# A change to a kernel

A Trainium2 kernel in raw Bass. Each change is traced through the code before it is run; then its result is given, and at the end why.

## The inputs

The reference program's inputs, by name, type and shape:

~~~text
x: float32 [12500, 128]
src: int32 [200000]
dst: int32 [200000]
edge_attr_64: float32 [200000, 64]
L0_gnn_W1: float32 [256, 128]
L0_gnn_b1: float32 [128]
L0_gnn_W2: float32 [128, 1]
L0_gnn_b2: float32 [1]
L0_gnn_Wl: float32 [128, 128]
L0_gnn_bl: float32 [128]
L1_gnn_W1: float32 [320, 128]
L1_gnn_b1: float32 [128]
L1_gnn_ln_g: float32 [128]
L1_gnn_ln_b: float32 [128]
L1_gnn_W2: float32 [128, 128]
L1_gnn_b2: float32 [128]
L1_gnn_gate_w: float32 [64, 1]
L1_gnn_gate_b: float32 [1]
L1_gnn_W_ih: float32 [384, 128]
L1_gnn_b_ih: float32 [384]
L1_gnn_W_hh: float32 [384, 128]
L1_gnn_b_hh: float32 [384]
~~~

## The kernel

This version passes the check below. Parts that the changes do not touch are left out, as marked.

~~~python
from contextlib import ExitStack, contextmanager
import concourse.bass as bass
from concourse import mybir
from concourse.alu_op_type import AluOpType as ALU
ACT = mybir.ActivationFunctionType
F32 = mybir.dt.float32
BF16 = mybir.dt.bfloat16
I32 = mybir.dt.int32
I16 = mybir.dt.int16
P = 128
N = 12500
E = 200000
D = 128
DE = 64
# ... lines 15 to 18 left out
STEPS = BLOCKS * P
G = 8
R = 4
GROUPS = STEPS // G
# ... lines 23 to 33 left out
        ap, engines=(engine,), min_val=0, max_val=most,
# ... lines 35 to 39 left out
    def sem(name):
        held.append(nc.alloc_semaphore(name))
        return held[-1]
# ... lines 43 to 85 left out
def weights_work(nc, s, ins, ctx, turn):
    sb = lambda name, shape, dt: ctx.enter_context(nc.sbuf_tensor(name, shape, dt))
    sem = s.sem
    raw = sb("w1_raw", [P, 4, D], F32)
    total = sb("w1_total", [P, 4], F32)
    mean = sb("w1_mean", [P, 4], F32)
    w2 = sb("w2_raw", [P, D], F32)
    wih, whh = sb("wih_raw", [P, 3, D], F32), sb("whh_raw", [P, 3, D], F32)
# ... lines 94 to 106 left out
    def load(sp):
# ... lines 108 to 114 left out
        sp.dma_start(whh[:, :, :], ins["L1_gnn_W_hh"].rearrange("(j p) d -> p j d", p=P)).then_inc(w_in, 16)
# ... lines 116 to 120 left out
    def store(sp):
# ... lines 122 to 125 left out
        sp.dma_start(s.wfold[:, :], fold[:, :]).then_inc(rows_out, 16)
        sp.dma_start(s.whh[:, :], whhT[:, :]).then_inc(rows_out, 16)
# ... lines 128 to 146 left out
    def centre(dve):
        dve.wait_ge(w_in, 16 * 11)
        dve.reduce_sum(total[:, :], raw[:, :, :], axis=mybir.AxisListType.X).then_inc(chain, 1)
        dve.wait_ge(chain, 1)
        dve.tensor_scalar(mean[:, :], total[:, :], 1.0 / D, None, ALU.mult).then_inc(chain, 1)
# ... lines 152 to 180 left out
def sort_plan():
# ... lines 182 to 197 left out
    plan, total, at = [], 2, 0
    for e in passes:
# ... lines 200 to 202 left out
        total, at = total + adds, left
    return plan
def sorted_at():
    _, before, adds, _, left = sort_plan()[-1]
# ... lines 207 to 214 left out
    for n, (e, before, adds, at, left) in enumerate(sort_plan()):
# ... lines 216 to 248 left out
    for e, before, adds, at, left in sort_plan():
# ... lines 250 to 262 left out
    for e, before, adds, at, left in sort_plan():
# ... lines 264 to 270 left out
def prepare_stage(nc, s, ins):
    with ExitStack() as ctx:
        sb = lambda name, shape, dt: ctx.enter_context(nc.sbuf_tensor(name, shape, dt))
        sem = s.sem
# ... lines 275 to 282 left out
        xT = sb("xT", [P, 2, 2 * P], F32)
# ... lines 284 to 301 left out
        with nc.Block() as block:
            @block.sync
            def _(sp):
# ... lines 305 to 325 left out
                sp.dma_start(s.bx[0:N, D:2 * D], ins["x"][:, :]).then_inc(x_copied, 16)
# ... lines 327 to 363 left out
            def _(act):
                def products(first, end):
                    for i in range(first, end):
                        if i < NG:
# ... lines 368 to 370 left out
                            nc.scalar.copy(xT[:, i % 2, :], xtp[:, i % 2, 0:2]).then_inc(xT_evac, 1)
# ... lines 372 to 440 left out
def regroup_stage(nc, s, ins):
    with ExitStack() as ctx:
        sb = lambda name, shape, dt: ctx.enter_context(nc.sbuf_tensor(name, shape, dt))
        sem = s.sem
# ... lines 445 to 450 left out
        counted, flag_made, edges_in = sem("falls_counted_up"), sem("flag_made"), sem("edges_again")
        numbered, keyed, key_out = sem("numbered"), sem("keyed"), sem("key_out")
# ... lines 453 to 459 left out
        with nc.Block() as block:
            @block.sync
            def _(sp):
                with sp.If(unsorted(sp, mybir.EngineType.SP)):
# ... lines 464 to 473 left out
                    with sp.Fori(0, CHUNKS - 1) as c:
                        sp.dma_start(edge[:, :], s.order[bass.ds(c * P, P), :]).then_inc(edge_in, 16)
                        sp.wait_ge(fetched, c * 32 + 32)
                        sp.sem_inc(go_sp, 1)
                        sp.dma_start(flat[bass.ds(c * P, P), :], key[:, :]).then_inc(moved, 16)
                        sp.dma_start(s.grouped_features[bass.ds(c * P, P), :], features[:, :]).then_inc(moved, 16)
# ... lines 480 to 487 left out
            def _(pool):
                with pool.If(unsorted(pool, mybir.EngineType.Pool)):
                    nc.gpsimd.iota(number[:, :], [[1, EC]], base=BASE, channel_multiplier=EC).then_inc(numbered, 1)
                    pool.wait_ge(key_out, 16)
                    with pool.Fori(0, CHUNKS) as c:
                        pool.wait_ge(edge_in, c * 16 + 16)
                        pool.sem_inc(go_pool, 1)
                        for rows, table in ((key, s.edge_key), (features, ins["edge_attr_64"])):
                            pool.indirect_dma_start(
                                out=rows[:, :], out_offset=None, in_=table[:, :],
                                in_offset=bass.IndirectOffsetOnAxis(ap=edge[:, 0:1], axis=0),
# ... lines 499 to 534 left out
def schedule_stage(nc, s):
    LAYERS = (0, 1)
    OFFSET = 2048
    with ExitStack() as ctx:
        def sb(name, shape, dt):
            return [ctx.enter_context(nc.sbuf_tensor(f"{name}_{l}", shape, dt)) for l in LAYERS]
        def sem(name):
            return [s.sem(f"{name}_{l}") for l in LAYERS]
# ... lines 543 to 549 left out
        before, smaller = sb("before", [TILES, TILES], F32), sb("smaller", [TILES, TILES], F32)
# ... lines 551 to 556 left out
        columns = sb("columns_sb", [P, GROUPS + 2, 2, G], I32)
# ... lines 558 to 568 left out
        counted = ctx.enter_context(nc.psum_tensor("counted", [P, 4, 512], F32))
# ... lines 570 to 580 left out
        chunk_made, tiles_made, made, stored = sem("chunk_made"), sem("tiles_made"), sem("made"), sem("stored")
# ... lines 582 to 589 left out
        rows_in = [[s.sem(f"rows_in{l}_{n}") for n in range(len(quads))] for l in LAYERS]
        with nc.Block() as block:
            @block.sync
            def _(sp):
# ... lines 594 to 608 left out
                def columns_out(l):
                    sp.wait_ge(made[l], 2 * len(quads) + 1)
                    sp.dma_start(s.columns[l][:, :, :, :], columns[l][:, :, :, :]).then_inc(stored[l], 16)
# ... lines 612 to 625 left out
            def _(pool):
                for l, keys in enumerate((s.keys0, s.keys1)):
                    pool.wait_ge(chunk_made[l], 1)
                    for b in range(BLOCKS):
                        pool.indirect_dma_start(
# ... lines 631 to 636 stand in the diff
                    pe.wait_ge(ended_made[l], 1)
                    for side_of in range(2):
                        for j in range(BLOCKS):
                            last = nc.tensor.matmul(few[l][0:TILES, side_of:side_of + 1],
                                                    ended[l][:, j, 1 - side_of:1 - side_of + TILES],
# ... lines 642 to 662 left out
                def count_steps(l):
                    if l:
                        pe.wait_ge(made[0], 2 * len(quads) + 1)
# ... lines 666 to 669 left out
                def turn_keys(l, quad):
                    b, e = quads[quad]
                    n = l * len(quads) + quad
                    pe.wait_ge(rows_in[l][quad], 16 * (e - b))
# ... lines 674 to 696 left out
            def _(dve):
# ... lines 698 to 701 left out
                for l in LAYERS:
                    dve.memset(ended[l][:, :, 0:1], 0.0)
                    dve.memset(columns[l][:, 0:2, 1, :], 0)
                    dve.memset(columns[l][:, GROUPS:GROUPS + 2, :, :], 0).then_inc(made[l], 1)
# ... lines 706 to 776 left out
                def place_tiles(l):
# ... lines 778 to 803 left out
                    dve.reduce_max(most[l][:, :, :], mids[l][:, :, :], axis=mybir.AxisListType.X).then_inc(sides[l], 1)
# ... lines 805 to 807 left out
                def split_keys(l, quad):
# ... lines 809 to 821 left out
                    dve.tensor_scalar(columns[l][:, groups, 0, :],
                                      stepkey[l].bitcast(I32)[:, cut].rearrange("p (g k) -> p g k", k=G), LOW, None,
                                      ALU.bitwise_and).then_inc(made[l], 1)
# ... lines 825 to 830 left out
                    dve.wait_ge(made[l], 1)
                    behind = slice(groups.start + 1 + l, groups.stop + 1 + l)
                    dve.scalar_tensor_tensor(
                        columns[l].bitcast(F32)[:, behind, 1, :],
                        counted[:, quad, 0:(e - b) * P].rearrange("p (g k) -> p g k", k=G), -float(P),
                        side[l][:, cut].rearrange("p (g k) -> p g k", k=G), ALU.mult, ALU.add).then_inc(made[l], 1)
# ... lines 837 to 856 left out
START0, START1 = 19, 18
# ... lines 858 to 861 left out
def loop_slots(engine, steps, nodes, last):
# ... lines 863 to 880 left out
    for g in range(GROUPS, last + 1):
        steps(g, g % R, g // R)
        nodes(g, g % R, g // R)
def most_tiles(g, most):
    if isinstance(g, int):
        return 0 if g < THREE else 3 if g < TWO else 2
    return most
def pair_at(start, q, o, phase):
# ... lines 889 to 891 left out
    if isinstance(i, int) and not 0 <= i < PAIRS:
        return None
    return i
def later(i, n):
    return not isinstance(i, int) or i >= n
def has(g, back):
    return not isinstance(g, int) or 0 <= g - back < GROUPS
def used(g, n):
    return not isinstance(g, int) or g >= n
def layer0_stage(nc, s, ins):
    W = D + 1
    LAST = START0 + 4 * (PAIRS - 1) + 15
    with ExitStack() as ctx:
        sb = lambda name, shape, dt: ctx.enter_context(nc.sbuf_tensor(name, shape, dt))
        ps = lambda name, shape, dt: ctx.enter_context(nc.psum_tensor(name, shape, dt))
# ... lines 907 to 913 stand in the diff
        off, off_made = sb("off", [P, G * P], F32), sem("off_made")
        logit = sb("logit", [P, 2, G], F32)
        sig = sb("sig", [P, 2, G], F32)
        mask = sb("mask", [P, 2, G], F32)
# ... lines 918 to 920 left out
        pre = ps("pre", [P, G, D], F32)
        out = ps("scattered", [P, 3, 512], F32)
        fixed = ps("fixed", [P, 2, D], F32)
        lane, weight = fixed[:, 0, :], fixed[:, 1, :]
        fixed_made = sem("fixed_made")
        slot = [(k // 3, (k % 3) * W) for k in range(G)]
        w_in, zeroed, steps_in = sem("w2_in"), sem("zeroed"), sem("steps_in")
        cols_in = [sem(f"cols_in{q}") for q in range(R)]
        spread_in = [sem(f"spread_in{q}") for q in range(R)]
        rows_in = [sem(f"bx_in{q}") for q in range(R)]
        hotT_made, pre_made, pre_used, dotted = sem("hotT_made"), sem("pre_made"), sem("pre_used"), sem("dotted")
        sig_made, mask_made, hotw_made = sem("sig_made"), sem("mask_made"), sem("hotw_made")
        scattered, added = sem("scattered_up"), sem("added")
        issue, act_go, sp_go, dve_go = sem("issue"), sem("act_go"), sem("sp_go"), sem("dve_go")
        tile_order = sb("order_row", [1, TILES], I16)
        step_rows = sb("step_rows0", [2, STEPS], I16)
        tile_of, in_bank = step_rows[0:1, :], step_rows[1:2, :]
        few_tiles = sb("few_tiles0", [1, 3 * GROUPS], I16)
        acc = s.acc
        wl, bias = sb("wl", [P, D], F32), sb("bias_rows", [P, 2, D], F32)
# ... lines 941 to 959 left out
        def tile_pair(engine, i):
            if isinstance(i, int) and i == PAIRS - 1:
                return load_values(nc, engine, tile_order[0:1, 2 * i:2 * i + 1], TILES - 2) + (TILES - 1,)
            return load_values(nc, engine, tile_order[0:1, bass.ds(i * 2, 2)], TILES - 2)
        with nc.Block() as block:
            @block.sync
            def _(sp):
                def load_cols(g, q):
                    sp.dma_start(cols[q][:, :, :].rearrange("p a k -> p (a k)"),
                                 s.columns[0].rearrange("p g a k -> p (g a k)")[:, bass.ds(g * (2 * G), 2 * G)]
                                 ).then_inc(cols_in[q], 16)
                def load_spread(g, q):
                    row = s.place_rows[0].rearrange("s e -> (s e)").rearrange("(a n) -> a n", a=1)
                    sp.dma_start(spread[q][:, :], row[:, bass.ds(g * (G * P), G * P)].to_broadcast([P, G * P])
                                 ).then_inc(spread_in[q], 16)
                def rows_of(table, tile, last_one):
                    if last_one:
                        return table[(TILES - 1) * P:N, :]
                    return table[bass.ds(tile * P, P), :]
                def load_x(i, there, done, padded):
                    tiles = tile_pair(mybir.EngineType.SP, i)
                    for t in range(2):
                        last_one = isinstance(i, int) and i == PAIRS - 1 and t == 1
# ... lines 983 to 985 left out
                        sp.dma_start(there[rows, t, :], rows_of(ins["x"], tiles[t], last_one)).then_inc(done, 16)
                def store_tiles(i, table, made, done):
                    tiles = tile_pair(mybir.EngineType.SP, i)
                    for t in range(2):
                        tile = tiles[t] * P
                        there = table[tile:tile + P, :] if isinstance(tile, int) else table[bass.ds(tile, P), :]
                        sp.dma_start(there, made[:, t, :]).then_inc(done, 16)
# ... lines 993 to 1006 left out
                sp.dma_start(bias[:, :, :].rearrange("p a d -> p (a d)"),
                             s.plain_rows[:, 0:2 * D].to_broadcast([P, 2 * D])).then_inc(w_in, 16)
                next1 = s.layer1
                for there, table in ((next1.tile_of, s.tile_of[1]), (next1.edge_of, s.edge_of),
                                     (next1.tile_order[:, :], s.tile_order[1]), (next1.in_bank, s.place_in_bank[1]),
                                     (next1.few_tiles[:, :], s.few_tiles[1])):
                    sp.dma_start(there, table[:, :]).then_inc(next1.steps_in, 16)
# ... lines 1014 to 1018 left out
                for side in range(2):
                    there = slice(side * DE, (side + 1) * DE)
                    sp.dma_start(next1.w1e2[there, side, 0:D], s.w1e[:, :]).then_inc(next1.w_in, 16)
                    sp.dma_start(next1.w1e2[there, side, D:W], ins["L1_gnn_gate_w"]).then_inc(next1.w_in, 16)
                sp.dma_start(next1.wfold[:, :], s.wfold[:, :]).then_inc(next1.w_in, 16)
                sp.dma_start(next1.whh[:, :], s.whh[:, :]).then_inc(next1.w_in, 16)
                sp.dma_start(next1.bias[:, :], s.row_parts[:, 4 * D:8 * D]).then_inc(next1.w_in, 16)
                sp.dma_start(next1.fold_row[:, :],
                             s.plain_rows[:, 2 * D:6 * D].to_broadcast([P, 4 * D])).then_inc(next1.w_in, 16)
                sp.wait_ge(steps_in, 64)
                def steps(g, q, o, early=False, most=0):
                    if used(g, R) and (has(g, 0) or has(g, 1)):
                        sp.wait_ge(rows_in[q], o * (16 * G))
                        sp.sem_inc(sp_go, 1)
                        if used(g, R + 1):
                            sp.wait_ge(hotw_made, (o - 1) * (2 * R) + 2 * q)
                            sp.sem_inc(sp_go, 1)
                        load_cols(g, q)
# ... lines 1037 to 1040 left out
                def nodes(g, q, o):
                    i = pair_at(START0, q, o, 2)
                    if i is not None:
                        if later(i, 1):
# ... lines 1045 to 1048 left out
                    if i is not None:
                        if later(i, 1):
# ... lines 1051 to 1073 left out
            def _(pool):
                for q in range(R):
                    nc.gpsimd.memset(bx[q][:, :, 2 * D:2 * D + 1], 1.0).then_inc(zeroed, 1)
                def gather(q):
                    for k in range(G):
                        pool.indirect_dma_start(
# ... lines 1080 to 1086 stand in the diff
                    for q in range(R):
                        pool.wait_ge(cols_in[q], o * 16 + 16)
                        pool.wait_ge(scattered, (o - 1) * (3 * R) + 3 * q + 3)
                        pool.sem_inc(issue, 1)
                        gather(q)
# ... lines 1092 to 1096 left out
            def _(pe):
# ... lines 1098 to 1100 left out
                def steps(g, q, o, early=False, most=0):
                    if has(g, 0):
                        par = q % 2
                        tiles = load_values(nc, mybir.EngineType.PE, tile_of[0:1, bass.ds(g * G, G)], TILES - 1)
                    folds = most_tiles(g - 1, most) if has(g, 1) else 0
                    if folds:
                        places = load_values(nc, mybir.EngineType.PE, in_bank[0:1, bass.ds((g - 1) * G, G)], 2 * W)
                    if has(g, 0):
                        pe.wait_ge(hotT_made, g + 1)
                        for half in range(2):
                            if used(g, 1):
                                pe.wait_ge(pre_used, g * 2 + half - 1)
                            for k in range(4 * half, 4 * half + 4):
                                last = nc.tensor.matmul(pre[:, k, :], hotT[par][:, k * P:(k + 1) * P],
                                                        s.near[:, bass.ds(tiles[k], 1), :], start=True, stop=True)
                            last.then_inc(pre_made, 1)
                    if folds:
                        v = (q - 1) % R
                        pe.wait_ge(added, max(g - 2, THREE) * G if isinstance(g, int) else g * G - 2 * G)
                        for k in range(G):
                            if k % 4 == 0:
                                pe.wait_ge(hotw_made, g * 2 + k // 4 - 1)
                            there = out[:, v % 2, 0:W] if k == 0 else out[:, v % 2, bass.ds(places[k], W)]
                            last = nc.tensor.matmul(there, hotw[v % 2][:, k, :], bx[v][:, k, D:D + W],
                                                    start=(k == 0), stop=(k == G - 1))
                        last.then_inc(scattered, 3)
                    elif has(g, 1):
                        v = (q - 1) % R
                        for k in range(G):
                            bank, at = slot[k]
# ... lines 1131 to 1134 left out
                            last = nc.tensor.matmul(out[:, bank, at:at + W], hotw[v % 2][:, k, :],
                                                    bx[v][:, k, D:D + W], start=True, stop=True)
                            if k in (2, 5, 7):
                                last.then_inc(scattered, 1)
                def nodes(g, q, o):
                    i = pair_at(START0, q, o, 2)
                    if i is not None:
                        pe.wait_ge(mixed_made, i + 1)
                        if later(i, 1):
# ... lines 1144 to 1171 left out
            def _(act):
# ... lines 1173 to 1175 left out
                def steps(g, q, o, early=False, most=0):
                    par, other = q % 2, 1 - q % 2
                    if has(g, 0):
# ... lines 1179 to 1182 left out
                        nc.scalar.activation(off[:, :], spread[q][:, :], ACT.Square,
                                             bias=s.minus_part[:, 0:1]).then_inc(off_made, 1)
# ... lines 1185 to 1190 left out
                    if has(g, 1):
# ... lines 1192 to 1195 left out
                        nc.scalar.activation(sig[:, other, :], logit[:, other, :], ACT.Sigmoid,
                                             bias=b2[:, 0:1]).then_inc(sig_made, 1)
# ... lines 1198 to 1201 left out
                        nc.scalar.activation(mask[:, other, :], sig[:, other, :], ACT.Identity,
                                             bias=tiny[:, 0:1]).then_inc(mask_made, 1)
                def nodes(g, q, o):
# ... lines 1205 to 1224 left out
                    if i is not None:
# ... lines 1226 to 1229 left out
                        nc.scalar.activation(std[:, :], mv[:, :, 1], ACT.Sqrt,
                                             bias=eps[:, 0:1]).then_inc(std_made, 1)
# ... lines 1232 to 1248 left out
            def _(dve):
# ... lines 1250 to 1252 left out
                dve.memset(acc[:, :, 0:W], 0.0).then_inc(zeroed, 1)
# ... lines 1254 to 1259 left out
                def steps(g, q, o, early=False, most=0):
                    par, other = q % 2, 1 - q % 2
                    v = (q - 1) % R
                    if has(g, 1):
                        dve.wait_ge(rows_in[v], o * (16 * G) + (0 if q == 0 else 16 * G))
                        if used(g, 2):
                            dve.wait_ge(dotted, g - 1)
                        for half in range(2):
                            dve.wait_ge(pre_made, g * 2 + half - 1)
                            cut = slice(4 * half, 4 * half + 4)
                            dve.tensor_tensor(h[:, cut, :], pre[:, cut, :], bx[v][:, cut, 0:D],
                                              ALU.add).then_inc(pre_used, 1)
                        if used(g, 3):
                            dve.wait_ge(sig_made, g - 2)
                        for half in range(2):
                            dve.wait_ge(pre_used, g * 2 + half - 1)
# ... lines 1276 to 1281 left out
                    if folds:
# ... lines 1283 to 1286 left out
                        for place, tile in zip((0, 2 * W, W), tiles):
                            there = acc[:, bass.ds(tile, 1), 0:W]
                            dve.tensor_tensor(there, there, out[:, q % 2:q % 2 + 1, place:place + W],
                                              ALU.add).then_inc(added, G // 2 if folds == 2 else 2 if place == W else 3)
                    elif adds:
                        tiles = load_values(nc, mybir.EngineType.DVE, tile_of[0:1, bass.ds((g - 2) * G, G)], TILES - 1)
                    if has(g, 1):
                        dve.wait_ge(cols_in[q], o * 16 + 16)
                        dve.wait_ge(mask_made, g)
                    for k in range(G):
                        if adds:
                            bank, at = slot[k]
                            if at == 0:
                                dve.wait_ge(scattered, g * 3 + bank - 5)
                            if used(g, 3) or k:
                                dve.wait_ge(added, g * G - 2 * G + k)
                            there = acc[:, bass.ds(tiles[k], 1), 0:W]
# ... lines 1304 to 1312 left out
                def nodes(g, q, o):
                    i = pair_at(START0, q, o, 5)
                    if i is not None:
# ... lines 1316 to 1319 left out
                        dve.tensor_tensor(y[:, :, :], y_ps.rearrange("p (t d) -> p t d", t=2),
                                          bias[:, 0:1, :].to_broadcast([P, 2, D]), ALU.add).then_inc(y_read, 1)
# ... lines 1322 to 1355 left out
                    if j is not None:
# ... lines 1357 to 1360 left out
                        dve.tensor_tensor(c[:, :, :], cd_ps[:, :, 0:D],
                                          bias[:, 1:2, :].to_broadcast([P, 2, D]), ALU.add).then_inc(c_made, 1)
                    if i is not None:
                        dve.wait_ge(rstd_made, i + 1)
                        if later(i, 1):
# ... lines 1366 to 1373 left out
                    if i is not None:
                        tiles = tile_pair(mybir.EngineType.DVE, i)
                        dve.wait_ge(added, min(g - 1, GROUPS) * G if isinstance(g, int) else g * G - G)
                        if later(i, 1):
# ... lines 1378 to 1380 left out
                        for t in range(2):
                            last = dve.tensor_copy(sums[:, t:t + 1, :], acc[:, bass.ds(tiles[t], 1), D:W])
# ... lines 1383 to 1395 left out
def layer1_early(nc, late):
    early = Shared()
    sb = lambda name, shape, dt: late.enter_context(nc.sbuf_tensor(name, shape, dt))
    sem = lambda name: late.enter_context(nc.semaphore(name))
    rows = sb("step_rows1", [3, STEPS], I16)
    early.tile_of, early.edge_of, early.in_bank = rows[0:1, :], rows[1:2, :], rows[2:3, :]
    early.few_tiles, early.tile_order = sb("few_tiles1", [1, 3 * GROUPS], I16), sb("order_row1", [1, TILES], I16)
    early.w1e2 = sb("w1e2", [P, 2, D + 1], F32)
    early.ln_g, early.neg_b, early.gb = (sb(n, [P, w], F32) for n, w in (("ln_g", D), ("neg_b", D), ("neg_gate_b", 1)))
    early.wfold, early.whh = sb("wfold_sb", [P, 3 * D], F32), sb("whh_sb", [P, 3 * D], F32)
    early.bias, early.fold_row = sb("gru_bias", [3, 4 * D], BF16), sb("fold_row", [P, 4 * D], F32)
    early.steps_in, early.w_in, early.clear = sem("steps1_in"), sem("w1_in"), sem("w1_clear")
    return early
def layer1_stage(nc, s, ins, result):
    W = D + 1
    LAST = START1 + 4 * (PAIRS - 1) + 17
    with ExitStack() as ctx:
        sb = lambda name, shape, dt: ctx.enter_context(nc.sbuf_tensor(name, shape, dt))
        ps = lambda name, shape, dt: ctx.enter_context(nc.psum_tensor(name, shape, dt))
        sem = s.sem
        early = s.layer1
        tile_of, edge_of, in_bank = early.tile_of, early.edge_of, early.in_bank
# ... lines 1418 to 1424 stand in the diff
        w1e2 = early.w1e2
        hotw = [sb(f"hotw1_{i}", [P, G, P], F32) for i in range(2)]
        h = [sb(f"h1_{i}", [P, G, W], F32) for i in range(2)]
        z = [sb(f"z{i}", [P, G, W], F32) for i in range(2)]
# ... lines 1429 to 1434 left out
        pre = ps("pre1", [P, 3, 512], F32)
        out = ps("scattered1", [P, 3, 512], F32)
        w_in, zeroed, steps_in, negated = early.w_in, sem("zeroed1"), early.steps_in, sem("negated")
        cols_in = [sem(f"cols1_in{q}") for q in range(R)]
        spread_in = [sem(f"spread1_in{q}") for q in range(2)]
        rows_in = [sem(f"c_in{q}") for q in range(R)]
        ef_in = [sem(f"ef_in{q}") for q in range(R)]
        hotT_made, ef_turned, efT_made = sem("hotT1_made"), sem("ef_turned"), sem("efT_made")
        pre_made, pre_used, gate_read = sem("pre1_made"), sem("pre1_used"), sem("gate_read")
# ... lines 1444 to 1451 left out
        slot = [(k // 3, (k % 3) * W) for k in range(G)]
        thirds = ((0, 3), (3, 6), (6, 8))
        wfold, whh, bias, fold_row = early.wfold, early.whh, early.bias, early.fold_row
        ones = sb("ones_three", [3, P], BF16)
        sums, aggT, xT = ([sb(f"{n}{t}", [P, P], F32) for t in range(2)] for n in ("sums", "aggT", "xT"))
        gru_in = sb("gru_in", [P, 2, 4 * D], F32)
# ... lines 1458 to 1462 left out
        gru = ps("gru", [P, 4 * D], F32)
# ... lines 1464 to 1472 left out
        def one_tile(engine, i, t):
            if isinstance(i, int) and i == PAIRS - 1 and t == 1:
                return TILES - 1
            r = i * 2 + t
            return load_values(nc, engine, tile_order[0:1, bass.ds(r, 1)], TILES - 2)[0]
        def tile_at(start, q, o, phase):
            for t in range(2):
                i = pair_at(start, q, o, phase + 2 * t)
# ... lines 1481 to 1486 stand in the diff
                def load_cols(g, q):
                    sp.dma_start(cols[q][:, :, :].rearrange("p a k -> p (a k)"),
                                 s.columns[1].rearrange("p g a k -> p (g a k)")[:, bass.ds(g * (2 * G), 2 * G)]
                                 ).then_inc(cols_in[q], 16)
                def load_spread(g, q):
                    row = s.place_rows[1].rearrange("s e -> (s e)").rearrange("(a n) -> a n", a=1)
                    sp.dma_start(spread[q % 2][:, :], row[:, bass.ds(g * (G * P), G * P)].to_broadcast([P, G * P])
# ... lines 1494 to 1499 left out
                def load_features(g, q, features):
                    edges = load_values(nc, mybir.EngineType.SP, edge_of[0:1, bass.ds(g * G, G)], (E - P) // 64)
                    for k in range(G):
                        sp.dma_start(ef[q][:, k, :],
                                     features[bass.ds(edges[k] * 64, P), :]).then_inc(ef_in[q], 16)
                def rows_at(table, tile):
                    return table[tile * P:tile * P + P, :] if isinstance(tile, int) else table[bass.ds(tile * P, P), :]
                def nodes(g, q, o):
                    i, t = tile_at(START1, q, o, 2)
                    if i is not None:
                        tile = one_tile(mybir.EngineType.SP, i, t)
                        if later(i, 1):
                            sp.wait_ge(gru_made, i * 2 + t - 1)
                            sp.sem_inc(sp_go, 1)
                        sp.dma_start(xT[t][:, :], rows_at(s.x1T, tile)).then_inc(xT_in[t], 16)
                    i = pair_at(START1, q, o, 8)
                    if i is not None:
                        tiles = [one_tile(mybir.EngineType.SP, i, t) for t in range(2)]
                        if later(i, 1):
# ... lines 1519 to 1522 left out
                    i = pair_at(START1, q, o, 17)
                    if i is not None:
# ... lines 1525 to 1527 left out
                        for t in range(2):
                            if isinstance(tiles[t], int):
# ... lines 1530 to 1533 left out
                def load_all(features):
# ... lines 1535 to 1539 left out
                    def steps(g, q, o, early=False, most=0):
                        if used(g, R) and (has(g, 0) or has(g, 2)):
                            sp.wait_ge(rows_in[q], o * (16 * G))
# ... lines 1543 to 1562 left out
            def _(pool):
                for i in range(2):
                    nc.gpsimd.memset(z[i][:, :, D:W], 1.0).then_inc(zeroed, 1)
                for q in range(R):
                    nc.gpsimd.memset(crows[q][:, :, D:W], 0.0).then_inc(zeroed, 1)
                def gather(q):
                    for k in range(G):
                        pool.indirect_dma_start(
                            out=crows[q][:, k, 0:D], out_offset=None, in_=s.c[:, :],
                            in_offset=bass.IndirectOffsetOnAxis(ap=cols[q][:, 0, k:k + 1], axis=0),
                        ).then_inc(rows_in[q], 16)
                for q in range(R):
                    pool.wait_ge(cols_in[q], 16)
                    gather(q)
                with pool.Fori(1, BODIES) as o:
                    for q in range(R):
                        pool.wait_ge(cols_in[q], o * 16 + 16)
                        pool.wait_ge(pre_used, (o - 1) * (3 * R) + 3 * q + 3)
# ... lines 1581 to 1583 left out
            def _(pe):
# ... lines 1585 to 1588 left out
                def turn_sums(q, o):
                    i, t = tile_at(START1, q, o, 2)
                    if i is not None:
                        pe.wait_ge(sums_made, i * 2 + t + 1)
                        pe.wait_ge(efT_made, min(o * R + q + 1, GROUPS) if isinstance(o, int) else o * R + q + 1)
                        nc.tensor.transpose(efT_ps[:, 0, :], sums[t][:, :], s.ident_f[:, :]).then_inc(T_made, 1)
                def steps(g, q, o, early=False, most=0):
                    if has(g, 0):
# ... lines 1597 to 1599 left out
                        i, t = tile_at(START1, (q - 1) % R, o - (1 if q == 0 else 0), 2)
# ... lines 1601 to 1607 left out
                    if has(g, 1):
                        par = (q - 1) % 2
                        tiles = load_values(nc, mybir.EngineType.PE, tile_of[0:1, bass.ds((g - 1) * G, G)], TILES - 1)
                        pe.wait_ge(efT_made, g)
                        pe.wait_ge(hotT_made, g)
                        for b, (first, end) in enumerate(thirds):
                            if used(g, 2):
                                pe.wait_ge(pre_used, g * 3 + b - 5)
                            for k in range(first, end):
                                at = slot[k][1]
                                nc.tensor.matmul(pre[:, b, at:at + W], efT[par][:, k // 2, :],
                                                 w1e2[:, k % 2, :], start=True, stop=False)
                                last = nc.tensor.matmul(pre[:, b, at:at + D], hotT[par][:, k * P:(k + 1) * P],
                                                        s.near[:, bass.ds(tiles[k], 1), :], start=False, stop=True)
                            last.then_inc(pre_made, 1)
                    folds = most_tiles(g - 3, most) if has(g, 3) else 0
                    if folds:
                        places = load_values(nc, mybir.EngineType.PE, in_bank[0:1, bass.ds((g - 3) * G, G)], 2 * W)
                    if not early:
                        turn_sums(q, o)
                    if folds:
                        par = (q - 3) % 2
                        pe.wait_ge(added, max(g - 4, THREE) * G + 1 if isinstance(g, int) else g * G - 4 * G + 1)
                        for k in range(G):
# ... lines 1632 to 1634 left out
                            there = out[:, par, 0:W] if k == 0 else out[:, par, bass.ds(places[k], W)]
                            last = nc.tensor.matmul(there, hotw[par][:, k, :], z[par][:, k, :],
                                                    start=(k == 0), stop=(k == G - 1))
                        last.then_inc(scattered, 3)
                    elif has(g, 3):
                        par = (q - 3) % 2
                        for k in range(G):
# ... lines 1642 to 1644 left out
                            bank, at = slot[k]
                            if used(g, 4) and at == 0:
                                pe.wait_ge(added, (g - 4) * G + min(k + 3, G) + 1)
                            last = nc.tensor.matmul(out[:, bank, at:at + W], hotw[par][:, k, :], z[par][:, k, :],
                                                    start=True, stop=True)
                            if k in (2, 5, 7):
                                last.then_inc(scattered, 1)
                def nodes(g, q, o):
                    i, t = tile_at(START1, q, o, 3)
# ... lines 1654 to 1665 stand in the diff
            def _(act):
                act.preload_act_table_set("natural_log_exp_and_others")
                act.wait_ge(negated, 2)
                act.wait_ge(steps_in, 80)
                def steps(g, q, o, early=False, most=0):
                    par, other = q % 2, 1 - q % 2
                    if has(g, 0):
                        act.wait_ge(ef_turned, g + 1)
                        if used(g, 2):
                            act.wait_ge(pre_used, g * 3 - 3)
# ... lines 1676 to 1681 left out
                        nc.scalar.activation(off[:, :], spread[q % 2][:, :], ACT.Square,
                                             bias=s.minus_part[:, 0:1]).then_inc(off_made, 1)
                        act.wait_ge(off_made, g + 1)
                        act.sem_inc(act_go, 1)
                        nc.scalar.activation(hotT[par][:, :], off[:, :], ACT.Relu, bias=s.one[:, 0:1],
                                             scale=-1.0).then_inc(hotT_made, 1)
                    if has(g, 1):
                        act.wait_ge(pre_used, g * 3)
# ... lines 1690 to 1692 left out
                        nc.scalar.activation(eg[:, other, :], h[other][:, :, D], ACT.Exp,
                                             bias=gb[:, 0:1], scale=-1.0).then_inc(gate_read, 1)
                    i, t = tile_at(START1, q, o, 2)
                    if i is not None and not early:
                        act.wait_ge(T_made, i * 2 + t + 1)
                        if later(i, 1):
                            act.wait_ge(gru_made, i * 2 + t - 1)
                        act.sem_inc(act_go, 1)
                        nc.scalar.copy(aggT[t][:, :], efT_ps[:, 0, :]).then_inc(T_evac, 1)
                    if has(g, 1):
# ... lines 1703 to 1712 left out
                        nc.scalar.activation(lnv[:, other, :], ss[:, other, :], ACT.Ln, bias=eps[:, 0:1],
# ... lines 1714 to 1720 left out
                def nodes(g, q, o):
                    i, t = tile_at(START1, q, o, 1)
                    if i is not None:
                        tile = one_tile(mybir.EngineType.Activation, i, t)
                        act.wait_ge(added, min(g - 3, GROUPS) * G + 1 if isinstance(g, int) else g * G - 3 * G + 1)
# ... lines 1726 to 1728 left out
                        there = acc[:, tile:tile + 1, 0:D] if isinstance(tile, int) else acc[:, bass.ds(tile, 1), 0:D]
                        nc.scalar.copy(sums[t][:, :], there).then_inc(sums_made, 1)
                    i = pair_at(START1, q, o, 7)
                    if i is not None:
# ... lines 1733 to 1737 left out
                        nc.scalar.activation(rz[:, :, :], gru_in[:, :, 0:2 * D], ACT.Sigmoid).then_inc(gates_up, 1)
# ... lines 1739 to 1748 left out
                    if i is not None:
# ... lines 1750 to 1753 left out
                        nc.scalar.activation(g_lnv[:, :], mv[:, :, 1], ACT.Ln, bias=eps[:, 0:1]).then_inc(g_ln_made, 1)
# ... lines 1755 to 1761 left out
            def _(dve):
                dve.memset(eps[:, :], 1e-5)
                dve.memset(ones[:, :], 1.0).then_inc(ones_made, 1)
                dve.memset(acc[:, :, 0:W], 0.0).then_inc(added, 1)
# ... lines 1766 to 1775 left out
                def steps(g, q, o, early=False, most=0):
# ... lines 1777 to 1785 left out
                    if has(g, 1):
                        p1 = (q - 1) % R
                        dve.wait_ge(rows_in[p1], o * (16 * G) + (0 if q == 0 else 16 * G))
# ... lines 1789 to 1792 left out
                        for b, (first, end) in enumerate(thirds):
                            dve.wait_ge(pre_made, g * 3 + b - 2)
                            made = pre[:, b, 0:(end - first) * W].rearrange("p (k d) -> p k d", d=W)
                            dve.tensor_tensor(h[other][:, first:end, :], made, crows[p1][:, first:end, :],
                                              ALU.add).then_inc(pre_used, 1)
# ... lines 1798 to 1806 left out
                    for k in range(G):
# ... lines 1808 to 1812 left out
                        if adds:
                            bank, at = slot[k]
                            if at == 0:
                                dve.wait_ge(scattered, g * 3 + bank - 8)
# ... lines 1817 to 1825 left out
                    if has(g, 2):
                        dve.wait_ge(cols_in[q], o * 16 + 16)
# ... lines 1828 to 1835 left out
                    if folds:
                        dve.wait_ge(scattered, (g - 2) * 3)
                        dve.wait_ge(added, (g - 3) * G + 1)
                        for first, tile in zip((0, 2 * W, W), tiles):
                            place = acc[:, bass.ds(tile, 1), 0:W]
                            dve.tensor_tensor(place, place, out[:, par1:par1 + 1, first:first + W],
                                              ALU.add).then_inc(added, G // 2 if folds == 2 else 2 if first == W else 3)
# ... lines 1843 to 1849 left out
                def nodes(g, q, o):
                    i = pair_at(START1, q, o, 12)
                    if i is not None:
                        dve.wait_ge(new_made, i + 1)
                        if later(i, 1):
# ... lines 1855 to 1870 left out
                    i = pair_at(START1, q, o, 8)
                    if i is not None:
                        dve.wait_ge(gates_up, i + 1)
                        dve.wait_ge(xb_in, i * 32 + 32)
                        if later(i, 1):
# ... lines 1876 to 1878 left out
                        dve.tensor_tensor(t1[:, :, :], rz[:, :, 0:D], gru_in[:, :, 3 * D:4 * D],
# ... lines 1880 to 1884 left out
                        dve.tensor_tensor(t2[:, :, :], t1[:, :, :], gru_in[:, :, 2 * D:3 * D],
# ... lines 1886 to 1888 left out
                    i, t = tile_at(START1, q, o, 4)
                    if i is not None:
                        tile = one_tile(mybir.EngineType.DVE, i, t)
                        dve.wait_ge(gru_made, i * 2 + t + 1)
                        if later(i, 1):
                            dve.wait_ge(t2_made, i)
# ... lines 1895 to 1901 stand in the diff
                        dve.wait_ge(g_rstd_made, i + 1)
                        if later(i, 1):
                            dve.wait_ge(o_out, i * 32)
                        dve.sem_inc(dve_go, 1)
                        for t in range(2):
# ... lines 1907 to 1913 left out
def program(nc, ins, out):
    with ExitStack() as ctx:
        s = Shared()
        sb = lambda name, shape, dt: ctx.enter_context(nc.sbuf_tensor(name, shape, dt))
        sem = lambda name: ctx.enter_context(nc.semaphore(name))
# ... lines 1919 to 1923 left out
        s.few_tiles = [nc.dram_tensor(f"few_tiles_row{l}", (1, 3 * GROUPS), I16).ap() for l in range(2)]
        s.tile_order = [nc.dram_tensor(f"tile_order{l}", (1, TILES), I16).ap() for l in range(2)]
        s.edge_of = nc.dram_tensor("edge_of", (1, STEPS), I16).ap()
        s.columns = [nc.dram_tensor(f"columns{l}", (P, GROUPS + 2, 2, G), I32).ap() for l in range(2)]
# ... lines 1928 to 1933 left out
        s.order = nc.dram_tensor("order", (KEYROWS * P, 1), I32).ap()
        s.grouped_features = nc.dram_tensor("grouped_features", (E, DE), F32).ap()
        s.bx = nc.dram_tensor("bx", (N, 2 * D), F32).ap()
        s.x1 = nc.dram_tensor("x1", (TILES * P, D), F32).ap()
        s.x1T = nc.dram_tensor("x1_turned", (TILES * P, P), F32).ap()
        s.c = nc.dram_tensor("c", (TILES * P, D), F32).ap()
        s.near = sb("near", [P, TILES, D], F32)
        s.w1cd, s.w1e = sb("w1cd", [P, 2 * D], F32), sb("w1e", [DE, D], F32)
# ... lines 1942 to 1947 stand in the diff
            s.lane_i, s.part_i = brief("lane_i", [P, P], I32), brief("part_i", [P, P], I32)
            s.lane_f, s.part_f = brief("lane_f", [P, P], F32), brief("part_f", [P, P], F32)
            s.ones_b = brief("ones_b", [P, P], BF16)
            s.src_i, s.dst_i, s.edges_in = brief("src_i", [P, EC], I32), brief("dst_i", [P, EC], I32), s.sem("edges_in")
# ... lines 1952 to 1959 left out
        with ExitStack() as late:
            s.acc = late.enter_context(nc.sbuf_tensor("acc", [P, TILES + 2, D + 1], F32))
# ... lines 1962 to 1981 left out
~~~

## The check

Each version is built for the chip and then run in the instruction-level simulator with its race detector on. The run must end, and the outputs must be finite and agree with the reference within bounds. A version can fail by a data race, a semaphore race, a deadlock, NaN or inf, wrong values, a read of memory that it has not written, or a refusal by the build. The simulator fills memory that was never written with NaN and refuses most reads of bytes that still belong to an earlier tile.

## Change 1, to the kernel above

~~~diff
--- before.py
+++ after.py
@@ -631,6 +631,12 @@
                             out=rows[l][:, b, :], out_offset=None, in_=keys[:, :],
                             in_offset=bass.IndirectOffsetOnAxis(ap=chunk_of[l][:, b:b + 1], axis=0),
                         ).then_inc(rows_in[l][b // 4], 16)
+                pool.wait_ge(made[0], 2)
+                for k in range(G):
+                    pool.indirect_dma_start(
+                        out=s.first_rows[:, k, 0:2 * D], out_offset=None, in_=s.bx[:, :],
+                        in_offset=bass.IndirectOffsetOnAxis(ap=columns[0][:, 0, 0, k:k + 1], axis=0),
+                    ).then_inc(s.first_in, 16)
             @block.tensor
             def _(pe):
                 def count(l):
@@ -907,7 +913,7 @@
         sem = s.sem
         cols = [sb(f"cols{q}", [P, 2, G], I32) for q in range(R)]
         spread = [sb(f"spread{q}", [P, G * P], BF16) for q in range(R)]
-        bx = [sb(f"bxrows{q}", [P, G, 2 * D + 1], F32) for q in range(R)]
+        bx = [s.first_rows] + [sb(f"bxrows{q}", [P, G, 2 * D + 1], F32) for q in range(1, R)]
         hotT = [sb(f"hotT{i}", [P, G * P], F32) for i in range(2)]
         hotw = [sb(f"hotw{i}", [P, G, P], F32) for i in range(2)]
         h = sb("h", [P, G, D], F32)
@@ -1080,7 +1086,9 @@
                             out=bx[q][:, k, 0:2 * D], out_offset=None, in_=s.bx[:, :],
                             in_offset=bass.IndirectOffsetOnAxis(ap=cols[q][:, 0, k:k + 1], axis=0),
                         ).then_inc(rows_in[q], 16)
-                for q in range(R):
+                pool.wait_ge(s.first_in, 16 * G)
+                pool.sem_inc(rows_in[0], 16 * G)
+                for q in range(1, R):
                     pool.wait_ge(cols_in[q], 16)
                     gather(q)
                 with pool.Fori(1, BODIES) as o:
@@ -1418,7 +1426,8 @@
         few_tiles, tile_order = early.few_tiles, early.tile_order
         cols = [sb(f"cols1_{q}", [P, 2, G], I32) for q in range(R)]
         spread = [sb(f"spread1_{q}", [P, G * P], BF16) for q in range(2)]
-        crows = [sb(f"crows{q}", [P, G, W], F32) for q in range(R)]
+        again = s.first_rows[:, :, :].rearrange("p k d -> p (k d)")[:, 0:G * W].rearrange("p (k d) -> p k d", d=W)
+        crows = [again] + [sb(f"crows{q}", [P, G, W], F32) for q in range(1, R)]
         ef = [sb(f"ef{q}", [P, G, DE], F32) for q in range(R)]
         hotT = [sb(f"hotT1_{i}", [P, G * P], F32) for i in range(2)]
         efT = [sb(f"efT{i}", [P, G // 2, P], F32) for i in range(2)]
@@ -1481,6 +1490,10 @@
                 if i is not None:
                     return i, t
             return None, 0
+        def gru_bank(i, t):
+            if not isinstance(i, int) or START1 + 4 * i + 3 + 2 * t <= GROUPS + 1:
+                return 0
+            return 1 + (i * 2 + t) % 3
         with nc.Block() as block:
             @block.sync
             def _(sp):
@@ -1654,12 +1667,16 @@
                     if i is not None:
                         pe.wait_ge(xT_in[t], i * 16 + 16)
                         pe.wait_ge(T_evac, i * 2 + t + 1)
-                        if later(i, 1) or t:
+                        bank = gru_bank(i, t)
+                        if bank:
+                            pe.wait_ge(pre_used, 3 * GROUPS)
+                        elif later(i, 1) or t:
                             pe.wait_ge(gru_read, i * 2 + t)
-                        nc.tensor.matmul(gru[:, :], ones[:, :], bias[:, :], start=True, stop=False)
-                        nc.tensor.matmul(gru[:, 0:2 * D], xT[t][:, :], whh[:, 0:2 * D], start=False, stop=False)
-                        nc.tensor.matmul(gru[:, 3 * D:4 * D], xT[t][:, :], whh[:, 2 * D:3 * D], start=False, stop=False)
-                        nc.tensor.matmul(gru[:, 0:3 * D], aggT[t][:, :], wfold[:, :],
+                        there = pre[:, bank - 1, :] if bank else gru[:, :]
+                        nc.tensor.matmul(there, ones[:, :], bias[:, :], start=True, stop=False)
+                        nc.tensor.matmul(there[:, 0:2 * D], xT[t][:, :], whh[:, 0:2 * D], start=False, stop=False)
+                        nc.tensor.matmul(there[:, 3 * D:4 * D], xT[t][:, :], whh[:, 2 * D:3 * D], start=False, stop=False)
+                        nc.tensor.matmul(there[:, 0:3 * D], aggT[t][:, :], wfold[:, :],
                                          start=False, stop=True).then_inc(gru_made, 1)
                 loop_slots(pe, steps, nodes, LAST)
             @block.scalar
@@ -1895,7 +1912,9 @@
                             dve.wait_ge(gates_up, i)
                         dve.sem_inc(dve_go, 1)
                         total = acc[:, tile, D:W] if isinstance(tile, int) else acc[:, bass.ds(tile, 1), D:W]
-                        dve.scalar_tensor_tensor(gru_in[:, t, :], fold_row[:, :], total, gru[:, :],
+                        bank = gru_bank(i, t)
+                        dve.scalar_tensor_tensor(gru_in[:, t, :], fold_row[:, :], total,
+                                                 pre[:, bank - 1, :] if bank else gru[:, :],
                                                  ALU.mult, ALU.add).then_inc(gru_read, 1)
                     i = pair_at(START1, q, o, 14)
                     if i is not None:
@@ -1942,6 +1961,8 @@
         s.wfold, s.whh = (nc.dram_tensor(n, (P, 3 * D), F32).ap() for n in ("wfold", "whhT"))
         s.row_parts = nc.dram_tensor("row_parts_table", (3, 10 * D), BF16).ap()
         s.plain_rows = nc.dram_tensor("plain_rows", (1, 6 * D), F32).ap()
+        s.first_rows = sb("bxrows0", [P, G, 2 * D + 1], F32)
+        s.first_in = sem("first_in")
         with ExitStack() as early:
             s.sem = early.enter_context(part_semaphores(nc))
             brief = lambda name, shape, dt: early.enter_context(nc.sbuf_tensor(name, shape, dt))
~~~

### Trace

**Step 1. Inventory.**
- Hunk 1: in `schedule_stage`, Pool waits `made[0] >= 2`, then issues eight gathers from `s.bx` into `s.first_rows`, indexed by `columns[0][:, 0, 0, k]`, on `s.first_in`.
- Hunk 2: layer 0's `bx[0]` becomes `s.first_rows`; `bx[1..3]` stay local.
- Hunk 3: layer 0's Pool replaces `wait cols_in[0] >= 16; gather(0)` with `wait first_in >= 128; sem_inc(rows_in[0], 128)`.
- Hunk 4: layer 1's `crows[0]` is a view of `s.first_rows`.
- Hunks 5 to 7: `gru_bank` sends late GRU tiles into the three banks of `pre`, on PE and DVE.
- Hunk 8: allocates `s.first_rows` and `s.first_in` for the whole program.

**Step 2. Are the early indices written?** On DVE, `made[0]` becomes 1 at the memset of the tail groups and 2 at the first `tensor_scalar(columns[l][:, groups, 0, :], ... LOW ...)`. All printed increments of `made[0]` are DVE's, in queue order. If quad 0 is first, value 2 covers `columns[0][:, 0, 0, :]`. The line choosing the quad order is left out. The later `scalar_tensor_tensor` writes the `1` half, different bytes. These are the same values that `load_cols(0, 0)` places in `cols[0][:, 0, :]`, so the gathered rows are the intended ones. Pool waits after issuing both layers' key gathers, so no printed producer of `made[0]` needs a later Pool instruction.

**Step 3. Destination bytes.** The gather writes columns 0 to 255 of each 257-wide row; layer 0's memset writes column 256. They are disjoint, and the ones column exists under the name `bx[0]`. The table `s.bx` is written in `prepare_stage`; its closing waits are left out, but if they cover its DMAs, the stage boundary separates it from this block.

**Step 4. Lifetime of the index tensor.** `columns[0]` belongs to the schedule stage's `ExitStack`, while `first_in` is waited on only by Pool in layer 0. Can layer 0's loads overwrite indices that a gather still reads? Pool's Q7 cores generate the SWDGE descriptors, so the index read belongs to descriptor generation rather than to the later data movement. What the block's end drains is not printed. This remains possible, not proven.

**Step 5. New count of `rows_in[0]`.** Pool waits for all eight gathers (8 * 16 = 128), then adds 128. Trip o = 1 issues eight more gathers, reaching 256. DVE at g = 1 waits `rows_in[0] >= 128`; SP at g = 4 waits `rows_in[0] >= 1 * 128`. The values match the old ones, and the increment follows the wait on the data. The read of `first_rows` is ordered.

**Step 6. Which wait left with the removed gather?** The old q = 0 trip had `pool.wait_ge(cols_in[0], 16)` before `gather(0)`. Hence `rows_in[0] >= 128` also meant that the first DMA into `cols[0]` had landed. The new Pool code starts `for q in range(1, R)` and does not wait on `cols_in[0]` until o = 1. Is the first load still issued? Its line is left out, but the old wait for 16 and the unchanged waits `o * 16 + 16` (32 at o = 1) require it, and the diff does not remove it.

**Step 7. Trace slot 0 on SP.** `load_cols` inside `steps` runs only if `used(g, R)`, so first at g = 4, q = 0, o = 1:
- `sp.wait_ge(rows_in[q], o * (16 * G))`: 128, now supplied by Pool after `first_in`.
- If the trip is a runtime one, `sp.wait_ge(hotw_made, (o - 1) * (2 * R) + 2 * q)`: 0, already met.
- `load_cols(4, 0)`: a DMA write of all of `cols[0]`.

The first load wrote the same `cols[0]`. What orders its completion before this second write? `first_in` concerns `s.first_rows` and may be complete before layer 0 begins. `steps_in >= 64` is another semaphore. On the other slots, q = 1 for example, `rows_in[1] >= 128` still follows `cols_in[1] >= 16`.

**Step 8. Is there another path through DVE?** DVE's `wait_ge(cols_in[q], o * 16 + 16)` is under `has(g, 1)`. At g = 0 that is false, so no consumer waits for slot 0 to hold 16. At g = 1 it waits on `cols_in[1]`. The next printed consumers of `cols_in[0]` are Pool at o = 1 and DVE at g = 4, both waiting for 32, which comes after the second load. Neither precedes that load's issue.

**Step 9. Does the common SP queue close it?** The Trainium skill's page on DMA bandwidth and descriptors says that DMAs on one queue start in order but writes may finish out of order, and that the ordering available is the completion semaphore. Both loads write the same 64 bytes per partition in 128 partitions. The second can land before the first, leaving group 0's indices for group 4. This is an unordered write pair on every schedule, although in time the first will usually be long finished.

**Step 10. Layer 1 alias.** `first_rows` has 8 * 257 = 2056 elements per partition; the view takes 8 * 129 = 1032. Layer 0's use is over by then, and Pool memsets column 128 of each new row. This is in bounds.

**Step 11. GRU banks.** A bank of `pre` is used only for g >= GROUPS + 2, after `pre_used >= 3 * GROUPS`, so all of DVE's reads of `pre` are done. Both engines compute the bank from the same integer i and t; runtime trips give 0. Each target is 512 fp32, one bank. Reuse comes after three tiles: can tile n + 3 overwrite n unread? Tile 2i + 3 needs ACT's `T_evac` at phase 4i + 8, and tile 2i + 4 at 4i + 10. Both follow ACT's gates for pair i at 4i + 7, which read `gru_in`; the wait there is left out, but it must cover both `gru_read` increments for the gates to be right. DVE's STT takes one PSUM tensor, with SBUF `total` as its scalar, so it is legal.

**Step 12. Weighing.** The growth is 8224 bytes per partition during the early stages, and no total can be formed. The index lifetime in step 4 is a possible second race. The firm finding is `cols[0]`: removing the first gather removed the only printed link from the first column load's completion to its replacement. The forecast is a data race reported on two SP DMA writes; the remaining doubt is a left-out SP wait or a detector that orders one queue's DMAs.

Verdict before the run: it fails with a data race (chance of passing: 23 in 100).

### Result

The version failed with a data race.

~~~text
RaceCondition: Single-core race (core 0)
WRITE(cols0) without proper synchronization with prior op WRITE(cols0) that updates cols_in0 to 16, but this WRITE only waited on cols_in0 >= 0 since its last clear or decrement (112 increments before that are not counted). Both are SDMA packets (numbered per (queue, engine) ring, over the whole run, in the order their producers registered them): prior is packets on HWDGE queue of SP (qSPDynamicHW) engines 0,1,2,3,4,5,6,7,8,9,10,11,12,13,14,15 (#147 on engine 0); current is packets on HWDGE queue of SP (qSPDynamicHW) engines 0,1,2,3,4,5,6,7,8,9,10,11,12,13,14,15 (#179 on engine 0): same ring ( [cut]
Prior Instruction I-4756 :  SP DMACopy out=[dt.int32@cols0_set:[[16, 128], [1, 16]]] in=[dt.int32@columns0_set:[[3360, 128], [1, 16]]] queue=qSPDynamicHW mode=Copy oob_is_err=True cce_op=AluOpType.bypass single_packet=False ant_dge_precooked=True  update:S[cols_in0]+=16
Current Instruction I-4792 :  SP DMACopy out=[dt.int32@cols0_set:[[16, 128], [1, 16]]] in=[dt.int32@columns0_set+64:[[3360, 128], [1, 16]]] queue=qSPDynamicHW mode=Copy oob_is_err=True cce_op=AluOpType.bypass single_packet=False ant_dge_precooked=True  update:S[cols_in0]+=16
~~~

## Trying a fix

Step 7 found it: the message's prior and current writes of `cols0` are slot 0's first load, raising `cols_in0` to 16, and its reload, waiting only for 0. Before adding to `rows_in[0]`, Pool must supply the removed wait for 16; slots 1 to 3 keep theirs.

~~~diff
--- before.py
+++ after.py
@@ -1088,4 +1088,5 @@
                         ).then_inc(rows_in[q], 16)
                 pool.wait_ge(s.first_in, 16 * G)
+                pool.wait_ge(cols_in[0], 16)
                 pool.sem_inc(rows_in[0], 16 * G)
                 for q in range(1, R):
~~~

Pool now adds 128 to `rows_in[0]` only after `cols_in[0]` holds 16, so SP's wait for 128 puts the reload behind the first load on every engine. The first load needs nothing from Pool as far as printed, so no deadlock is expected, and no count or space changes. A race over the schedule stage's `columns[0]`, or one in the layer 1 banks of `pre`, may have been hidden; both look less likely than a pass. Chance of passing: 84 in 100.

The patched version stopped with an error in the simulator.

~~~text
RuntimeError: Attempt to update semaphore #119 bx_in0 in software dma but it must start at 0 and instead its value is 128
~~~

### A second try, on top of the first

The race report is gone, but the patch fell short: another fault of the change, hidden behind the race, now shows. Semaphore 119, `bx_in0`, is layer 0's `rows_in[0]`. Pool's `pool.sem_inc(rows_in[0], 16 * G)` adds 16 * 8 = 128, the reported value, before any gather has used it. The first software DMA on it comes at o = 1 and must find 0. That added line of change 1 is the fault, so the early gathers must themselves count on the semaphore that slot 0 uses: `first_in` becomes `rows_in[0]`, starts at 0 and holds 128 after eight gathers. Its count then says nothing of `cols0`, so SP must wait for the earlier column load itself, `cols_in[q] >= o * 16`. Slots 1 to 3 keep their semaphores.

~~~diff
--- before.py
+++ after.py
@@ -934,5 +934,5 @@
         cols_in = [sem(f"cols_in{q}") for q in range(R)]
         spread_in = [sem(f"spread_in{q}") for q in range(R)]
-        rows_in = [sem(f"bx_in{q}") for q in range(R)]
+        rows_in = [s.first_in] + [sem(f"bx_in{q}") for q in range(1, R)]
         hotT_made, pre_made, pre_used, dotted = sem("hotT_made"), sem("pre_made"), sem("pre_used"), sem("dotted")
         sig_made, mask_made, hotw_made = sem("sig_made"), sem("mask_made"), sem("hotw_made")
@@ -1036,4 +1036,5 @@
                     if used(g, R) and (has(g, 0) or has(g, 1)):
                         sp.wait_ge(rows_in[q], o * (16 * G))
+                        sp.wait_ge(cols_in[q], o * 16)
                         sp.sem_inc(sp_go, 1)
                         if used(g, R + 1):
@@ -1088,6 +1089,4 @@
                         ).then_inc(rows_in[q], 16)
                 pool.wait_ge(s.first_in, 16 * G)
-                pool.wait_ge(cols_in[0], 16)
-                pool.sem_inc(rows_in[0], 16 * G)
                 for q in range(1, R):
                     pool.wait_ge(cols_in[q], 16)
~~~

Only gathers now count on `first_in`: 128 early, 256 after o = 1, so every consumer's threshold holds. Before group 4 * o + q, slot q has had o column loads, so SP's new wait for `o * 16` can be met and orders each reload after the last. The risks are a left-out rule for semaphores that outlive a stage, and a hidden race on `columns[0]` or the banks of `pre`. A pass remains the likelier outcome. Chance of passing: 77 in 100.

The patched version passed the check.

The run confirms that the patch cures both faults; the patched version was not run on a chip. At o = 1 the new SP wait orders slot 0's reload; elsewhere it repeats order already there. "Its count then says nothing of `cols0`" holds for the first 128 alone. That slots start with one load rests on left-out lines. One wait after `steps_in` could serve.

## Why change 1 failed

Two rules decide the case, both from the Trainium skill's page on DMA bandwidth and descriptors. First, sharing a ring does not order two writes; the first DMA has to be known complete before the second is issued, here by a wait on its completion semaphore. In the kernel before the change, Pool made that wait ahead of gathering slot 0, and SP inherited it through `rows_in[0]`. A chip could otherwise keep group 0's indices for group 4, which is unlikely after so long a gap and was not run.

Second, a software DMA's semaphore has to be 0 when a software DMA first uses it. Before the change the gathers alone counted on `rows_in[0]`, so it began at 0. The relay by `sem_inc` broke this, however well its value matched the old count. Letting the early gathers count on that same semaphore keeps both the value and the start.

The trace in hindsight. The forecast of a data race was right and reached by the true cause. Steps 6 to 9 decided it, and they hold. Recounted: 8 * 16 = 128, 16 int32 = 64 bytes per partition, 8 * 257 * 4 = 8224. The first message settles step 6's inference that the left-out first load is issued, and both doubts of step 12: no left-out SP wait covers it, and the detector does not order a ring's writes.

Step 5 recounted `rows_in[0]` correctly but looked only at its values and its order, not at which kind of instruction raises the semaphore first. That second fault was hidden by the race and showed once the race was gone.

Steps 2, 3, 4 and 11 rested partly on left-out lines. For the possible race of step 4, the lifetime of `columns[0]`, the check reported nothing in the patched version; on a chip it is not run.

To carry over. When a first load's consumer is moved elsewhere, list what its wait ordered besides its own read: here the next DMA into the same buffer had relied on it, and sharing a ring with the first load does not order the writes. When a count is passed on to a semaphore that software DMAs also raise, check that it is still 0 at the first of them; a matching total is not enough.
